# A change to a kernel

A Trainium2 kernel in raw Bass. Each change is traced through the code before it is run; then its result is given, and at the end why.

## The inputs

From the reference program:

~~~python
kernel_name = 'mk_xattn_ffn_d2_seqx_r8_f5d6c7'
~~~

The reference program's inputs, by name, type and shape:

~~~text
x: float32 [16, 100, 256]
ctx_512: float32 [16, 1444, 64]
L0_xattn_Wq: float32 [2048, 256]
L0_xattn_w_kc_q: float32 [16, 128, 192]
L0_xattn_w_kc_kv: float32 [16, 128, 64]
L0_xattn_W_qr: float32 [16, 192, 64]
L0_xattn_W_kr: float32 [16, 64, 64]
L0_xattn_Wo: float32 [256, 2048]
L0_ffn_router_w: float32 [8, 256]
L0_ffn_Wg: float32 [8, 688, 256]
L0_ffn_Wu: float32 [8, 688, 256]
L0_ffn_Wd: float32 [8, 256, 688]
L1_xattn_Wq: float32 [256, 256]
L1_xattn_Wkv_expand: float32 [512, 64]
L1_xattn_Wout: float32 [256, 256]
L1_ffn_gate_w: float32 [16, 256]
L1_ffn_w1: float32 [16, 256, 176]
L1_ffn_w2: float32 [16, 176, 256]
L1_ffn_sw1: float32 [1, 256, 176]
L1_ffn_sw2: float32 [1, 176, 256]
~~~

## The kernel

This version passes the check below. Parts that the changes do not touch are left out, as marked.

~~~python
from contextlib import ExitStack
import concourse.bass as bass
from concourse import mybir
ALU = mybir.AluOpType
ACT = mybir.ActivationFunctionType
F32 = mybir.dt.float32
F32R = mybir.dt.float32r
BF16 = mybir.dt.bfloat16
U32 = mybir.dt.uint32
AX = mybir.AxisListType
P = 128
B, S, D = 16, 100, 256
SK, DC = 1444, 64
H = 16
# ... lines 15 to 19 left out
HALF = DQ // 2
# ... lines 21 to 24 left out
E0, E1 = 8, 16
TOK = 256
TOK1 = P
# ... lines 28 to 34 stand in the diff
        self.banks = ctx.enter_context(nc.psum_tensor("banks", [P, 8, PSUM_COLS], F32))
        self.psum = [self.banks[:, i, :] for i in range(8)]
        self.stats = fixed(ctx, nc, "stats", [S, B, 6])
# ... lines 38 to 40 left out
    def sem(self, name):
        self.sems.append(self.nc.alloc_semaphore(name=name))
        return self.sems[-1]
# ... lines 44 to 47 left out
def fixed(ctx, nc, name, shape, dtype=F32):
    return ctx.enter_context(nc.sbuf_tensor(name, shape, dtype))
def as_f32(ap):
    return ap.bitcast(F32)
def layernorm(core, tag, X, XN, ident, XH, XL, known=0, loads=None, first=None):
    nc, psum = core.nc, core.psum
    with ExitStack() as ctx:
# ... lines 55 to 62 left out
        with nc.Block() as block:
            @block.sync
            def _(sp):
                if loads:
                    loads(sp)
            @block.vector
            def _(v):
# ... lines 70 to 86 left out
                nc.vector.scalar_tensor_tensor(var, diff, 0.25, sq, ALU.mult, ALU.add).then_inc(var_ready, 1)
# ... lines 88 to 94 left out
                for b in range(B):
                    nc.vector.tensor_scalar(XN[:, b, :], X[:, b, :], small[:, 0, b:b + 1], small[:, 3, b:b + 1],
                                            ALU.subtract, ALU.mult).then_inc(xn_ready, 1)
# ... lines 98 to 103 left out
            def _(act):
                act.wait_ge(var_ready, 1)
                nc.scalar.activation(small[:, 2, :], small[:, 1, :], ACT.Sqrt).then_inc(std_ready, 1)
                if first:
                    first[1](act)
                for n in range(NC * KD):
                    c, k = divmod(n, KD)
                    act.wait_ge(turned, n + 1)
                    nc.scalar.activation(XH[:, k, c * CH:(c + 1) * CH], psum[n][:, 0:CH], ACT.Copy).then_inc(hi_ready, 1)
            @block.tensor
            def _(pe):
                if first:
                    first[0](pe)
                for n in range(NC * KD):
                    c, k = divmod(n, KD)
                    pe.wait_ge(xn_ready, (c + 1) * CB)
                    for t in range(CB):
                        last = nc.tensor.transpose(psum[n][:, t * S:(t + 1) * S],
                                                   XN[:, c * CB + t, k * P:(k + 1) * P], ident[0:S, 0:S])
                    last.then_inc(turned, 1)
# ... lines 124 to 133 left out
        self.dram = dram
# ... lines 135 to 144 left out
        dram = self.dram
# ... lines 146 to 151 left out
def fold_weights(core, w, AH, AL, M2, BB):
# ... lines 153 to 160 left out
    with nc.Block() as block:
        @block.tensor
        def _(pe):
            pe.wait_ge(w.in_q, 32)
            for h in range(H):
                if h >= 2:
                    pe.wait_ge(a_lo, h - 1)
                for k in range(KD):
                    last = nc.tensor.matmul(psum[h % 2][:, k * DQ:(k + 1) * DQ], wq[:, h, k * P:(k + 1) * P],
                                            wkq[:, h, :], start=True, stop=True)
                last.then_inc(a_ready, 1)
            pe.wait_ge(w.in_r, 32)
            pe.wait_ge(w.in_o, 32)
            for h in range(H):
                if h >= 2:
                    pe.wait_ge(m_out, h - 1)
                    pe.wait_ge(b_out, h - 1)
                for half in range(2):
                    nc.tensor.matmul(psum[2 + h % 2][0:HALF, half * DC:(half + 1) * DC],
                                     wqr[:, h, half * HALF:(half + 1) * HALF], wkr[:, h, :], start=True, stop=True)
                nc.tensor.matmul(psum[4 + h % 2][0:DC, 0:D], wkv[:, h, :], wo[:, h, :],
                                 start=True, stop=True).then_inc(mb_ready, 1)
        @block.scalar
        def _(act):
            for h in range(H):
                act.wait_ge(a_ready, h + 1)
                nc.scalar.activation(AH[:, :, h, :], psum[h % 2][:, 0:KD * DQ].rearrange("p (k q) -> p k q", k=KD),
                                     ACT.Copy).then_inc(a_hi, 1)
            for h in range(H):
                act.wait_ge(mb_ready, h + 1)
                nc.scalar.activation(BB[(h % 2) * DC:(h % 2 + 1) * DC, h // 2, :], psum[4 + h % 2][0:DC, 0:D],
                                     ACT.Copy).then_inc(b_out, 1)
        @block.vector
        def _(v):
            for h in range(H):
                v.wait_ge(a_hi, h + 1)
                nc.vector.tensor_tensor(AL[:, :, h, :], psum[h % 2][:, 0:KD * DQ].rearrange("p (k q) -> p k q", k=KD),
                                        as_f32(AH[:, :, h, :]), ALU.subtract).then_inc(a_lo, 1)
            for h in range(H):
# ... lines 200 to 208 stand in the diff
        prod = fixed(ctx, nc, "rope_prod", [HALF, 2, 4, CH])
        rot = fixed(ctx, nc, "rotated", [HALF, TURNS, 2, CH])
        out_h = fixed(ctx, nc, "q_out_h", [P, SLOTS, CH], F32R)
        out_l = fixed(ctx, nc, "q_out_l", [P, SLOTS, CH], F32R)
        zeros = fixed(ctx, nc, "zeros", [P, 14, D])
        zeros_set = core.sem("lq_zeros")
        cleared = core.sem("lq_cleared")
# ... lines 216 to 223 left out
        sent = [core.sem(f"lq_sent{i}") for i in range(SLOTS)]
        with nc.Block() as block:
            @block.sync
# ... lines 227 to 234 stand in the diff
                    for j in range(HP):
                        sp.wait_ge(lo_done, c * HP + (BUFS + j + 1))
                        for row, part in enumerate((out_h, out_l)):
                            for o in range(2):
                                sp.dma_start(queries[c * CB:(c + 1) * CB].rearrange("b p h s -> p h b s")[row * DC:(row + 1) * DC, 2 * j + o],
                                             as_f32(part[o * DC:(o + 1) * DC, j % SLOTS, :]).rearrange("p (b s) -> p b s", b=CB)
# ... lines 241 to 247 stand in the diff
                    pe.wait_ge(rot_done, c * H + (BUFS + 2 * j + 2))
                    pe.wait_ge(lo_done, c * HP + (j + 1))
                    for half in range(2):
                        for o in range(2):
                            h = 2 * j + o
                            last = nc.tensor.matmul(psum[4 + j % 2][o * DC:(o + 1) * DC, 0:CH], M2[:, half, h, :],
# ... lines 254 to 256 left out
                for n in range(NC * H):
                    c, h = divmod(n, H)
                    pe.wait_ge(mul_done, n + 1)
                    for half in range(2):
                        last = split_products(nc, psum[2 * (h % 2) + half][0:HALF, 0:CH],
                                              [(AH[:, k, h, half * HALF:(half + 1) * HALF],
                                                AL[:, k, h, half * HALF:(half + 1) * HALF],
                                                XH[:, k, c * CH:(c + 1) * CH], XL[:, k, c * CH:(c + 1) * CH]) for k in range(KD)])
# ... lines 265 to 269 left out
            def _(v):
                v.memset(zeros[:], 0.0).then_inc(zeros_set, 1)
# ... lines 272 to 295 left out
            def _(pool):
                pool.sem_inc(rot_done, BUFS)
                for c in range(NC):
                    for h in range(H):
                        pool.wait_ge(mul_half, c * H + (h + 1))
                        if h % 2 == 0:
                            pool.wait_ge(qq_ready, c * HP + (h // 2 + 1))
                        for half in range(2):
                            if half:
                                pool.wait_ge(mul_done, c * H + (BUFS + h + 1))
                            last = nc.gpsimd.tensor_tensor(rot[:, h % TURNS, half, :], prod[:, h % 2, 2 * half, :],
                                                           prod[:, h % 2, 2 * half + 1, :], ALU.add)
                        last.then_inc(rot_done, 1)
            @block.scalar
            def _(act):
                for c in range(NC):
                    for j in range(HP):
                        act.wait_ge(qq_ready, c * HP + (TURNS // 2 + j + 1))
                        act.wait_ge(sent[j % SLOTS], c * (64 * HP // SLOTS) + (16 + 64 * (j // SLOTS)))
                        nc.scalar.activation(out_h[:, j % SLOTS, :], psum[4 + j % 2][:, 0:CH], ACT.Copy).then_inc(hi_done, 1)
def latent_attention(core, dram, X, ident, queries, recips, BB):
    nc, psum, banks = core.nc, core.psum, core.banks
    BUFS = 3
# ... lines 319 to 337 left out
    with ExitStack() as ctx:
# ... lines 339 to 348 left out
        R = fixed(ctx, nc, "R", [P, EB, 2, CH])
# ... lines 350 to 397 left out
        def query_loads(sp, b, r):
            sp.dma_start(as_f32(QS[r][:, 0:H * S]), queries[b].rearrange("p h s -> p (h s)")).then_inc(q_in[r], 16)
            sp.dma_start(as_f32(QB[r][DC:, 0:H * S]),
                         queries[b].rearrange("p h s -> p (h s)")[0:DC]).then_inc(q_in[r], 16)
# ... lines 402 to 418 left out
        def rotate_part(eng, ops, b, i):
# ... lines 420 to 425 left out
            if i < 4:
                row = i // 2
                ins = ops.tensor_tensor(raw[:, row, half], raw[:, row, half], ropeT[:, row, half], ALU.mult)
            elif i < 6:
                a, z = (i - 4) * DC // 2, (5 - i) * DC // 2
                ins = ops.tensor_tensor(prodk[:, :, a:a + DC // 2], rawk[:, :, z:z + DC // 2],
                                        ropek[:, 1, :, a:a + DC // 2], ALU.mult)
            elif i == 6:
                parts_done(6)
                ins = ops.tensor_tensor(rawk[:], rawk[:], ropek[:, 0], ALU.mult)
            elif i < 9:
                half = slice((i - 7) * KR, (i - 6) * KR)
                parts_done(4)
                ins = ops.tensor_tensor(raw[:, 0, half], raw[:, 0, half], raw[:, 1, half], ALU.add)
            elif i == 9:
                parts_done(7)
                ins = ops.tensor_tensor(KV[r][:], rawk[:], prodk[:], ALU.add)
            else:
# ... lines 444 to 446 left out
                ins = ops.tensor_tensor(KB[r][DC:, half], raw[DC:, 0, half], as_f32(KH[r][DC:, half]), ALU.subtract)
# ... lines 448 to 470 left out
        def turn_max(pe, b):
            pe.wait_ge(nm_ready, b_val(b) + 1)
            nc.tensor.transpose(psum[MISC][0:QT, 0:P], NM[:, :], ident[:, :]).then_inc(turned, 1)
# ... lines 474 to 481 left out
        def reduce_pair(v, b, i):
# ... lines 483 to 486 left out
            nc.vector.tensor_reduce(PM[:, 2 * i:2 * i + n], banks[:, k:k + n, 0:KW], AX.X, ALU.max).then_inc(red_done, 1)
# ... lines 488 to 493 left out
        def sum_even(v, b, n):
# ... lines 495 to 500 left out
            elif t < KT - 1:
                ins = nc.vector.tensor_tensor(acc, acc, tile_of(n, 0), ALU.add)
            else:
                if b is not FIRST:
                    v.wait_ge(sum_done, b_val(b) * 2 + (p - 1))
                ins = nc.vector.tensor_tensor(ES[:, p, 0, :], acc, tile_of(n, 0), ALU.add)
            ins.then_inc(even_sum, 1)
        def sum_odd(pool, b, n):
# ... lines 509 to 519 left out
            nc.gpsimd.tensor_tensor(out, first, tile_of(n, 1), ALU.add).then_inc(odd_sum, 1)
# ... lines 521 to 540 left out
        def divide(v, b):
# ... lines 542 to 544 left out
            nc.vector.tensor_tensor(CT[:].rearrange("p h s -> p (h s)"), CU[b_mod(b)][:].rearrange("p g c -> p (g c)"),
                                    RS[:].rearrange("p h s -> p (h s)"), ALU.mult).then_inc(ct_ready, 1)
# ... lines 547 to 551 left out
        def add_output(v, b):
            v.wait_ge(out_ready, b_val(b) + 2)
            x = X[:, b_val(b), :]
            nc.vector.tensor_tensor(x, psum[MISC][0:S, 0:D], x, ALU.add).then_inc(res_done, 1)
# ... lines 556 to 572 left out
        with nc.Block() as block:
            @block.sync
            def _(sp):
# ... lines 576 to 601 left out
            def _(pool):
                pool.wait_ge(consts, 32)
                pool.wait_ge(pads, BUFS)
                pool.wait_ge(k_ready, 1)
                for i in range(ROT - 1):
                    rotate_part(pool, nc.gpsimd, FIRST + 1, i)
                def step(b, has_next, has_keys):
                    for n in range(NS):
                        sum_odd(pool, b, n)
                        if n in ROT_AT and has_keys:
                            if n == ROT_AT[9]:
                                pool.wait_ge(av_done, b_val(b) * NS + EB)
                            rotate_part(pool, nc.gpsimd, b + 2, ROT_AT.index(n))
                steps(pool, step)
            @block.scalar
            def _(act):
# ... lines 618 to 655 left out
            def _(pe):
# ... lines 657 to 725 left out
            def _(v):
# ... lines 727 to 753 left out
                def step(b, has_next, has_keys):
                    for n in range(NS):
# ... lines 756 to 769 left out
                        if n == 2 * OUT_AT + 2 and b is not FIRST:
# ... lines 771 to 781 left out
class RouterInputs:
    NAMES = ("router", "iota", "steps", "below", "order", "tri")
    def __init__(self, core, ctx, dram, tag, E):
        nc = core.nc
        self.dram, self.tag = dram, tag
        self.router = fixed(ctx, nc, tag + "wr", [P, KD, E])
        self.iota = fixed(ctx, nc, tag + "iota", [S, E])
        self.steps = fixed(ctx, nc, tag + "steps", list(dram[tag + "steps"].shape))
        self.below = fixed(ctx, nc, tag + "below", [S, E, E])
        self.order = fixed(ctx, nc, tag + "order", list(dram[tag + "order"].shape))
        self.tri = fixed(ctx, nc, tag + "tri", [S, S])
        self.tiles_of = (self.router, self.iota, self.steps, self.below, self.order, self.tri)
# ... lines 794 to 797 left out
class Chain:
    def __init__(self, eng, sem):
        self.eng, self.sem, self.done = eng, sem, 0
    def apart(self, ins):
        self.done += 1
        ins.then_inc(self.sem, 1)
    def catch_up(self):
        self.eng.wait_ge(self.sem, self.done)
# ... lines 806 to 812 stand in the diff
    LISTED = inputs.order.shape[1]
    with ExitStack() as ctx:
        iota, below, tri = inputs.iota, inputs.below, inputs.tri
        steps = fixed(ctx, nc, tag + "tok_steps", [S, FULL])
# ... lines 817 to 822 stand in the diff
        sc = fixed(ctx, nc, tag + "sc", [S, B, E])
        top = fixed(ctx, nc, tag + "top", [S, B, 8])
        idx = fixed(ctx, nc, tag + "idx", [S, B, 8], U32)
        idf = fixed(ctx, nc, tag + "idf", [S, B, 8])
        one = fixed(ctx, nc, tag + "one", [S, B, E])
        two = fixed(ctx, nc, tag + "two", [S, B, E])
        both = fixed(ctx, nc, tag + "both", [S, B + 1, E], BF16)
        place = fixed(ctx, nc, tag + "place", [S, B, E])
        over = fixed(ctx, nc, tag + "over", [S, E, FULL])
        used = fixed(ctx, nc, tag + "used", [S, E])
        before = fixed(ctx, nc, tag + "before", [S, E, E])
# ... lines 834 to 845 left out
        chosen = core.sem(tag + "chosen")
        ranked = core.sem(tag + "ranked")
# ... lines 848 to 853 stand in the diff
                pe.wait_ge(parts, 1)
                for c in range(NC):
                    cols = slice(c * CH, (c + 1) * CH)
                    todo = [(w[:, k, :], x[:, k, cols]) for k in range(KD) for x in (XH, XL) for w in (WH, WL)]
                    for n, (lhs, rhs) in enumerate(todo):
                        last = nc.tensor.matmul(psum[2 + c][:, 0:CH], lhs, rhs, start=n == 0, stop=n == len(todo) - 1)
                    last.then_inc(flat_ready, 1)
                for b in range(B):
                    if b % CB == 0:
                        pe.wait_ge(flat_in, b // CB + 1)
                    last = nc.tensor.transpose(psum[0][0:S, b * E:(b + 1) * E], flat[:, b * S:(b + 1) * S], ident[0:E, 0:E])
                last.then_inc(scores, 1)
                pe.wait_ge(chosen, 1)
                nc.tensor.matmul(psum[1][0:S, 0:(B + 1) * E], trib[:], both[:].rearrange("p b e -> p (b e)"),
                                 start=True, stop=False)
                for b in range(B):
                    later = B - b
# ... lines 871 to 876 stand in the diff
                    act.wait_ge(flat_ready, c + 1)
                    nc.scalar.activation(flat[:, c * CH:(c + 1) * CH], psum[2 + c][0:E, 0:CH], ACT.Copy).then_inc(flat_in, 1)
                if grouped:
                    act.wait_ge(scores, 1)
                    nc.scalar.activation(sc[:].rearrange("p b e -> p (b e)"), psum[0][0:S, 0:B * E],
                                         ACT.Sigmoid).then_inc(given, 1)
                else:
                    act.wait_ge(asked, 1)
                    nc.scalar.activation(w[:, 1, :], w[:, 0, :], ACT.Exp).then_inc(given, 1)
            @block.vector
            def _(v):
# ... lines 888 to 891 left out
                v.wait_ge(inputs.loaded, 16 * len(inputs.NAMES))
                do(vec.tensor_copy(WH[:, :, 0:E], inputs.router[:]))
                vec.tensor_tensor(WL[:, :, 0:E], inputs.router[:], as_f32(WH[:, :, 0:E]), ALU.subtract).then_inc(parts, 1)
                vec.tensor_scalar(steps[:], inputs.order[:, 0:FULL], float(tok), None, ALU.mult)
# ... lines 896 to 901 stand in the diff
                do(vec.memset(both[:, B:, :], 0.0))
                if grouped:
# ... lines 904 to 906 left out
                    for n, (i, j) in enumerate(pairs):
                        do.apart(vec.tensor_tensor(sums[:, :, :, n], g[:, :, :, i], g[:, :, :, j], ALU.add))
                    do.catch_up()
                    do(vec.tensor_reduce(gs[:], sums[:], AX.X, ALU.max))
                    for i in range(G):
                        this = gs[:, :, i:i + 1]
                        if i:
                            do.apart(vec.tensor_tensor(ahead[:, :, i, 0:i], gs[:, :, 0:i], this.to_broadcast([S, B, i]), ALU.is_ge))
                        if i + 1 < G:
                            do.apart(vec.tensor_tensor(ahead[:, :, i, i + 1:], gs[:, :, i + 1:],
                                                       this.to_broadcast([S, B, G - 1 - i]), ALU.is_gt))
                    do.catch_up()
                    do(vec.tensor_reduce(rank[:], ahead[:], AX.X, ALU.add))
                    do(vec.tensor_scalar(rank[:], rank[:], 2.0, None, ALU.is_lt))
                    for i in range(G):
                        do.apart(vec.tensor_tensor(g[:, :, :, i], g[:, :, :, i], rank[:], ALU.mult))
# ... lines 923 to 926 left out
                for b in range(B):
                    do.apart(vec.max(top[:, b, :], sc[:, b, :]))
                do.catch_up()
                for b in range(B):
                    do.apart(vec.max_index(idx[:, b, :], top[:, b, :], sc[:, b, :]))
                do.catch_up()
                do(vec.tensor_copy(idf[:], idx[:]))
                for n, hot in enumerate((one, two)):
                    do.apart(vec.tensor_tensor(hot[:], iota[:].rearrange("p (o e) -> p o e", o=1).to_broadcast([S, B, E]),
                                         idf[:, :, n:n + 1].to_broadcast([S, B, E]), ALU.is_equal))
                do.catch_up()
                vec.tensor_tensor(both[:, 0:B, :], one[:], two[:], ALU.add).then_inc(chosen, 1)
# ... lines 939 to 974 left out
def experts(core, dram, tag, X, XN, ident, slots, w, tile_expert, rows_in, rows_out, E, NU, TR, NT, tiles, first_tile, BUFS,
            finish):
    nc, psum = core.nc, core.psum
    I = TR * NT
    HT = TOK // P
# ... lines 980 to 982 left out
    RING = 4
    LOOPS, REST = divmod(tiles - max(first_tile, 1), BUFS)
    assert REST >= 1 and max(first_tile - 1, 0) % BUFS == 0 and BUFS * NT % HB == 0 and YB + BUFS <= 8
    with ExitStack() as ctx:
# ... lines 987 to 992 left out
        xg = [fixed(ctx, nc, f"{tag}xg{u}", [P, HT, D]) for u in range(BUFS)]
        xh = [fixed(ctx, nc, f"{tag}xh{u}", [P, KD, TOK], F32R) for u in range(BUFS)]
        xl = [fixed(ctx, nc, f"{tag}xl{u}", [P, KD, TOK], F32R) for u in range(BUFS)]
        ys = [fixed(ctx, nc, f"{tag}ys{u}", [P, HT, D]) for u in range(BUFS)]
# ... lines 997 to 1000 left out
        back = fixed(ctx, nc, tag + "back", [S, RING, 2, D])
        shared = fixed(ctx, nc, tag + "shared", [S, B, D]) if first_tile else None
        scattered = core.sem(tag + "scattered")
        w_in = [core.sem(f"{tag}w_in{u}") for u in range(BUFS)]
        x_in = [core.sem(f"{tag}x_in{u}") for u in range(BUFS)]
# ... lines 1006 to 1017 left out
        y_done = core.sem(tag + "y")
        stored = [core.sem(f"{tag}stored{u}") for u in range(BUFS)]
        back_in = [core.sem(f"{tag}back{i}") for i in range(RING)]
# ... lines 1021 to 1023 left out
        def steps(eng, body):
# ... lines 1025 to 1029 left out
            base = max(first_tile, 1)
# ... lines 1031 to 1040 left out
        with nc.Block() as block:
            @block.sync
            def _(sp):
# ... lines 1044 to 1057 left out
                def load_rows(k, u):
                    sp.wait_ge(turned, k + 1)
                    sp.dma_start(xg[u][:], rows_in[bass.ts(k, TOK)].rearrange("(j p) d -> p j d", p=P)).then_inc(x_in[u], 16)
                def store(k, u):
                    sp.wait_ge(y_done, k + (BUFS + 1))
                    sp.dma_start(rows_out[bass.ts(k, TOK)].rearrange("(j p) d -> p j d", p=P), ys[u][:]).then_inc(stored[u], 16)
# ... lines 1064 to 1067 left out
                for k in range(HEAD):
                    if k >= BUFS:
                        load_weights(k, k % BUFS)
                    if k == first_tile:
                        sp.wait_ge(scattered, 16 * 2 * B)
# ... lines 1073 to 1086 left out
                if first_tile:
                    sp.dma_start(shared[:], rows_out[0:B * S].rearrange("(b s) d -> s b d", b=B)).then_inc(shared_in, 16)
# ... lines 1089 to 1092 left out
            def _(pool):
                def scatter(i):
                    n, b = divmod(i, B)
                    pool.indirect_dma_start(rows_in[:, :], bass.IndirectOffsetOnAxis(slots[:, n, b:b + 1], 0),
                                            XN[:, b, :], None).then_inc(scattered, 16)
                SHARE = -(-2 * B // max(first_tile - 3, 1))
                for k in range(first_tile):
                    for i in range(SHARE * k, min(SHARE * (k + 1), 2 * B)):
                        scatter(i)
                if not first_tile:
                    for i in range(2 * B):
                        scatter(i)
                for u, s in enumerate(stored):
                    pool.wait_ge(s, 16 * (1 + len(range(u, tiles, BUFS))))
                for b in range(B):
                    if b >= RING:
                        pool.wait_ge(added, b - RING + 1)
                    for n in range(2):
                        pool.indirect_dma_start(back[:, b % RING, n, :], None, rows_out[0:tiles * TOK, :],
                                                bass.IndirectOffsetOnAxis(slots[:, n, b:b + 1], 0)).then_inc(back_in[b % RING], 16)
            @block.tensor
            def _(pe):
                pe.sem_inc(down_done, BUFS * NT)
                pe.sem_inc(turned, BUFS)
                def turn(k, u, m):
                    pe.wait_ge(x_in[u], m * 16 + 16)
# ... lines 1119 to 1136 left out
                def down(k, u, t):
                    pe.wait_ge(hl_ready, k * NT + (HB + t + 1))
                    pe.wait_ge(dl_ready, k * NT + (BUFS * NT + t + 1))
                    if t == 0:
                        pe.wait_ge(y_done, k + 1)
# ... lines 1142 to 1163 left out
            def _(act):
# ... lines 1165 to 1217 left out
            def _(v):
# ... lines 1219 to 1222 left out
                v.sem_inc(y_done, BUFS)
# ... lines 1224 to 1228 left out
                def weights_low(k, u, part):
                    v.wait_ge(w_hi, k * (KD + 1) + (part + 1))
                    ins = nc.vector.tensor_tensor(UL[u][:, part], stage_u[u][:, part], as_f32(UH[u][:, part]), ALU.subtract)
# ... lines 1232 to 1237 left out
                def sums_out(k, u, m):
                    v.wait_ge(down_done, k * NT + (BUFS * NT + NT))
                    v.wait_ge(stored[u], m * 16 + 16)
                    nc.vector.tensor_copy(ys[u][:].rearrange("p j d -> p (j d)"), psum[YB + u][:, 0:HT * D]).then_inc(y_done, 1)
                def step(k, u, m):
                    def hidden(t):
# ... lines 1244 to 1246 left out
                        nc.vector.tensor_tensor(HF[:, b, :], psum[b][0:TR, TOK:2 * TOK], G[:, b, :], ALU.mult).then_inc(h_ready, 1)
# ... lines 1248 to 1281 left out
                if first_tile:
                    v.wait_ge(shared_in, 16)
                    nc.vector.tensor_tensor(X[:], X[:], shared[:], ALU.add).then_inc(first_in, 1)
                    v.wait_ge(first_in, 1)
                for b in range(B):
                    v.wait_ge(back_in[b % RING], 32 * (b // RING + 1))
                    for n in range(2):
                        ins = nc.vector.scalar_tensor_tensor(X[:, b, :], back[:, b % RING, n, :], w[:, 2 + n, b:b + 1],
                                                             X[:, b, :], ALU.mult, ALU.add)
# ... lines 1291 to 1296 left out
def gated_moe(core, dram, X, ident, rows_in, rows_out):
    nc = core.nc
    tag, tiles = "m0_", most_tiles(E0)
    with ExitStack() as ctx:
        XN = fixed(ctx, nc, tag + "XN", [S, B, D])
        slots = fixed(ctx, nc, tag + "slots", [S, 2, B], U32)
        w = fixed(ctx, nc, tag + "w", [S, 4, B])
        tile_expert = fixed(ctx, nc, tag + "tile_expert", [S, tiles], U32)
        with ExitStack() as stage:
            XH = fixed(stage, nc, tag + "XH", [P, KD, B * S], F32R)
            XL = fixed(stage, nc, tag + "XL", [P, KD, B * S], F32R)
            inputs = RouterInputs(core, stage, dram, tag, E0)
            layernorm(core, tag + "ln_", X, XN, ident, XH, XL, B - 1, inputs.load)
            route(core, inputs, tag, ident, XH, XL, E0, slots, w, tile_expert, tiles, TOK, False)
        experts(core, dram, tag, X, XN, ident, slots, w, tile_expert, rows_in, rows_out, E0, 2, 116, 6, tiles, 0, 2, None)
class GroupedWeights:
    I, TR, NT = 176, 88, 2
    def __init__(self, core, ctx, dram):
        nc = core.nc
        self.dram = dram
        self.up = fixed(ctx, nc, "m1_up", [P, E1 + 1, KD, self.I])
        self.down = fixed(ctx, nc, "m1_down", [self.TR, E1 + 1, self.NT, D])
        self.loaded = nc.alloc_semaphore(name="m1_weights")
    def load(self, sp):
        sp.dma_start(self.up[:].rearrange("p e k i -> p e (k i)"),
# ... lines 1322 to 1332 stand in the diff
        XH = fixed(ctx, nc, tag + "XH", [P, KD, B * S], F32R)
        XL = fixed(ctx, nc, tag + "XL", [P, KD, B * S], F32R)
# ... lines 1335 to 1343 stand in the diff
    UP, XB, HB, TB, YB = 0, 0, 2, 4, 6
    NU = NC * NT
    PAIRS = B // 2
    with ExitStack() as ctx:
# ... lines 1348 to 1354 stand in the diff
        ys = fixed(ctx, nc, "g_ys", [P, BUFS, D])
        back = fixed(ctx, nc, "g_back", [S, RING, 2, D])
        scattered = core.sem("g_scattered")
# ... lines 1358 to 1360 left out
        s_hid = core.sem("g_shid")
        s_down = core.sem("g_sdown")
# ... lines 1363 to 1368 stand in the diff
        hid_turned = core.sem("g_hidturned")
        ht_ready = core.sem("g_ht")
        down_done = core.sem("g_down")
        y_done = core.sem("g_y")
        stored = [core.sem(f"g_stored{u}") for u in range(BUFS)]
        back_in = [core.sem(f"g_back{b}") for b in range(B)]
# ... lines 1375 to 1377 left out
        with nc.Block() as block:
            @block.sync
            def _(sp):
# ... lines 1381 to 1400 stand in the diff
                sp.wait_ge(written, 16 * B)
            @block.gpsimd
# ... lines 1403 to 1416 stand in the diff
                pe.wait_ge(split_lo, KD)
                for n in range(NU):
# ... lines 1419 to 1422 left out
                    split_products(nc, psum[UP + n % 4][0:TR, 0:CH],
                                   [(SH[:, q, part], SL[:, q, part], XH[:, q, cols], XL[:, q, cols])
                                    for q in range(KD)]).then_inc(s_up, 1)
                for m in range(PAIRS):
# ... lines 1427 to 1429 left out
                    for j in range(2):
                        b = 2 * m + j
                        for t in range(NT):
                            last = nc.tensor.matmul(psum[YB + m % 2][0:S, j * D:(j + 1) * D], hidden[:, t, b * S:(b + 1) * S],
                                                    DW[:, E1, t, :], start=t == 0 and j == 0, stop=t == NT - 1 and j == 1)
                    last.then_inc(s_down, 1)
                def turn(k):
                    pe.wait_ge(x_in[k % BUFS], 16 * (k // BUFS + 1))
                    if k >= 2:
                        pe.wait_ge(xt_ready, k - 1)
                    for q in range(KD):
                        last = nc.tensor.transpose(psum[XB + k % 2][:, q * P:(q + 1) * P], xg[:, k % BUFS, q * P:(q + 1) * P],
                                                   ident[:, :])
                    last.then_inc(turned, 1)
                def expert_of(k):
                    return bass.ds(pe.value_load(tile_expert[0:1, k:k + 1], min_val=0, max_val=E1 - 1), 1)
# ... lines 1446 to 1461 left out
                def down(k, e):
                    pe.wait_ge(ht_ready, k + 1)
                    if k >= 2:
                        pe.wait_ge(y_done, k - 1)
# ... lines 1466 to 1483 left out
            def _(act):
                act.wait_ge(weights.loaded, 32)
                for q in range(KD):
                    nc.scalar.activation(SH[:, q], UW[:, E1, q], ACT.Copy).then_inc(split_hi, 1)
# ... lines 1488 to 1497 left out
                def hidden_out(k):
# ... lines 1499 to 1501 left out
                    nc.scalar.activation(ht[:, k % 2].rearrange("p t n -> p (t n)"), psum[TB + k % 2][0:TR, 0:NT * TOK1],
# ... lines 1503 to 1509 left out
            def _(v):
                for q in range(KD):
                    v.wait_ge(split_hi, q + 1)
                    nc.vector.tensor_tensor(SL[:, q], UW[:, E1, q], as_f32(SH[:, q]), ALU.subtract).then_inc(split_lo, 1)
                for m in range(PAIRS):
                    v.wait_ge(s_down, m + 1)
                    rows = X[:, 2 * m:2 * m + 2, :].rearrange("p b d -> p (b d)")
                    nc.vector.tensor_tensor(rows, rows, psum[YB + m % 2][0:S, 0:2 * D], ALU.add).then_inc(s_added, 1)
                def turned_out(k):
                    v.wait_ge(turned, k + 1)
# ... lines 1520 to 1525 stand in the diff
                        v.wait_ge(stored[k % BUFS], 16 * (k // BUFS))
                    nc.vector.tensor_copy(ys[:, k % BUFS, :], psum[YB + k % 2][:, 0:D]).then_inc(y_done, 1)
                turned_out(0)
                for k in range(tiles + 2):
                    if k + 1 < tiles:
                        turned_out(k + 1)
                    if k >= 2:
# ... lines 1533 to 1539 stand in the diff
                        ins.then_inc(added if n else first_in, 1)
                        if not n:
                            v.wait_ge(first_in, b + 1)
def causal_attention(core, dram, X, ident, later):
    nc, psum = core.nc, core.psum
    HT = H // KD
    SCALE = HD ** -0.5
    with ExitStack() as ctx:
        XH = fixed(ctx, nc, "XH_c", [P, KD, B * S], F32R)
        XL = fixed(ctx, nc, "XL_c", [P, KD, B * S], F32R)
# ... lines 1550 to 1585 left out
        with ExitStack() as stage:
            XN = fixed(stage, nc, "XN_c", [S, B, D])
# ... lines 1588 to 1594 left out
        tiles = [("v", b, 0) for b in range(B)] + [("q", k, c) for c in range(NC) for k in range(KD)]
# ... lines 1596 to 1600 left out
        with nc.Block() as block:
            @block.tensor
            def _(pe):
                for n, (kind, k, c) in enumerate(tiles):
                    if n >= 8:
                        pe.wait_ge(moved_v if n % 2 else moved_a, (n - 8) // 2 + 1)
                    if n == B:
                        pe.wait_ge(parts, 1)
                    out = psum[n % 8]
                    cols = slice(c * CH, (c + 1) * CH)
                    if kind == "q":
                        last = split_products(nc, out[:, 0:CH], [(wqh[:, j, k * P:(k + 1) * P], wql[:, j, k * P:(k + 1) * P],
                                                                  XH[:, j, cols], XL[:, j, cols]) for j in range(KD)])
                    else:
                        last = nc.tensor.matmul(out[0:S, 0:D], lat[:, k * S:(k + 1) * S], wv[:], start=True, stop=True)
                    last.then_inc(proj, 1)
            @block.scalar
            def _(act):
                for n in range(0, len(tiles), 2):
                    act.wait_ge(proj, n + 1)
                    nc.scalar.activation(*place(n), ACT.Copy).then_inc(moved_a, 1)
            @block.vector
            def _(v):
                do = Chain(v, chain)
                v.wait_ge(loaded, 16 * 4)
                do(nc.vector.tensor_copy(wqh[:], wq[:]))
                nc.vector.tensor_tensor(wql[:], wq[:], as_f32(wqh[:]), ALU.subtract).then_inc(parts, 1)
                nc.vector.tensor_copy(maskb[:], mask[:])
                nc.vector.tensor_copy(identb[:], ident[0:S, 0:S])
                for n in range(1, len(tiles), 2):
                    v.wait_ge(proj, n + 1)
                    nc.vector.tensor_copy(*place(n)).then_inc(moved_v, 1)
# ... lines 1633 to 1670 left out
        with nc.Block() as block:
            @block.tensor
            def _(pe):
# ... lines 1674 to 1733 left out
            def _(act):
# ... lines 1735 to 1764 left out
            def _(v):
                def operands(i, u):
# ... lines 1767 to 1771 left out
                    nc.vector.tensor_copy(qb[u][:], QT[:, u, bass.ts(i, S)]).then_inc(ops_ready, 1)
                def maxima(i, u):
# ... lines 1774 to 1782 left out
                    nc.vector.tensor_scalar(nmax[u][:, 1, :], nmax[u][:, 0, :], -SCALE, None, ALU.mult).then_inc(neg_ready, 1)
# ... lines 1784 to 1789 left out
                def step(i, w):
# ... lines 1791 to 1807 left out
                    if has(i, 2, B + 1):
                        v.wait_ge(y_ready, i)
                        nc.vector.tensor_tensor(X[:, i - 2, :], psum[LB][0:S, 0:D], X[:, i - 2, :], ALU.add).then_inc(x_done, 1)
                    if has(i, 1, B):
# ... lines 1812 to 1819 left out
                        nc.vector.tensor_tensor(O[:].rearrange("p (h d) -> p h d", h=H),
                                                psum[OB][0:S, 0:D].rearrange("p (h d) -> p h d", h=H),
                                                rsum[:].rearrange("p (h o) -> p h o", o=1).to_broadcast([S, H, HD]),
                                                ALU.mult).then_inc(on_ready, 1)
                steps(v, step)
def model(nc, dram, out):
    with ExitStack() as ctx:
        core = Core(nc, ctx)
        X = fixed(ctx, nc, "X", [S, B, D])
        ident = fixed(ctx, nc, "ident", [P, P])
        loaded = core.sem("loaded")
        queries = nc.dram_tensor("queries", (B, P, H, S), F32).ap()
# ... lines 1832 to 1837 stand in the diff
                sp.dma_start(X[:], dram["x"].rearrange("b s d -> s b d")).then_inc(loaded, 16)
                sp.dma_start(ident[:], dram["ident"]).then_inc(loaded, 16)
                sp.wait_ge(loaded, 32)
        with ExitStack() as layer:
            BB = fixed(layer, nc, "BB", [P, H // 2, D])
            with ExitStack() as stage:
                XH = fixed(stage, nc, "XH_a", [P, KD, B * S], F32R)
                XL = fixed(stage, nc, "XL_a", [P, KD, B * S], F32R)
                AH = fixed(stage, nc, "AH", [P, KD, H, DQ], F32R)
                AL = fixed(stage, nc, "AL", [P, KD, H, DQ], F32R)
                M2 = fixed(stage, nc, "M2", [HALF, 2, H, DC])
                with ExitStack() as norm:
                    XN = fixed(norm, nc, "XN_a", [S, B, D])
# ... lines 1851 to 1863 stand in the diff
    f = np.arange(length, dtype=np.float32)[:, None] * inv.astype(np.float32)[None, :]
    return np.repeat(np.sin(f), 2, axis=-1), np.repeat(np.cos(f), 2, axis=-1)
def layouts(inputs):
    import numpy as np
    a = {k: np.asarray(v) for k, v in inputs.items()}
    T = np.ascontiguousarray
    out = {
# ... lines 1871 to 1877 left out
        "ident": np.eye(P, dtype=np.float32),
# ... lines 1879 to 1885 left out
    padded = np.zeros((B, SKP, DC), np.float32)
# ... lines 1887 to 1892 left out
    table = np.zeros((2, SKP, DC), np.float32)
    table[0, :SK], table[1, :SK] = cos, sin
    out["rope_k"] = T(table.reshape(2, KT, P, DC).transpose(2, 0, 1, 3))
    ones = np.zeros((P, KT, 2), np.float32)
# ... lines 1897 to 1905 left out
    E, I, NI, TR = 8, 688, 696, 116
# ... lines 1907 to 1922 left out
    E, I, TR = 16, 176, 88
# ... lines 1924 to 1935 left out
    out[tag + "order"] = every(np.arange(tiles))
    out[tag + "tri"] = np.triu(np.ones((S, S), np.float32), 1)
def kernel(**inputs):
# ... lines 1939 to 1943 left out
    arrays, dram = {}, {}
    for name, a in layouts(inputs).items():
        a = _np.ascontiguousarray(a)
        arrays[f"in_{name}"] = a
        dram[name] = nc.dram_tensor(f"in_{name}", a.shape, _mybir.dt.from_np(a.dtype), kind="ExternalInput").ap()
# ... lines 1949 to 1952 left out
~~~

## The check

Each version is built for the chip and then run in the instruction-level simulator with its race detector on. The run must end, and the outputs must be finite and agree with the reference within bounds. A version can fail by a data race, a semaphore race, a deadlock, NaN or inf, wrong values, a read of memory that it has not written, or a refusal by the build. The simulator fills memory that was never written with NaN and refuses most reads of bytes that still belong to an earlier tile.

## Change 1, to the kernel above

~~~diff
--- before.py
+++ after.py
@@ -28,7 +28,9 @@
 PSUM_COLS = 512
 def most_tiles(experts, tok=TOK):
     return (2 * B * S + experts * (tok - 1)) // tok
-ROWS = TOK * (-(-B * S // TOK) + most_tiles(E1))
+ROWS = TOK * most_tiles(E0)
+ROWS1 = TOK1 * most_tiles(E1, TOK1)
+DW1 = D + 1
 class Core:
     def __init__(self, nc, ctx):
         self.nc, self.ctx = nc, ctx
@@ -200,9 +202,10 @@
                 v.wait_ge(mb_ready, h + 1)
                 nc.vector.tensor_copy(M2[:, :, h, :],
                                       psum[2 + h % 2][0:HALF, 0:2 * DC].rearrange("p (a c) -> p a c", a=2)).then_inc(m_out, 1)
-def latent_queries(core, dram, XH, XL, AH, AL, M2, queries, rows_in):
+def latent_queries(core, dram, XH, XL, AH, AL, M2, queries, rows_in, tagged_rows):
     nc, psum = core.nc, core.psum
     SLOTS, BUFS, TURNS = 2, 2, 4
+    CLEAR = ROWS1 // P * DW1 // 4
     HP = H // 2
     with ExitStack() as ctx:
         rope = fixed(ctx, nc, "rope_q", [HALF, 4, S])
@@ -227,8 +230,11 @@
             def _(sp):
                 sp.dma_start(rope[:], dram["rope_q"]).then_inc(rope_in, 16)
                 sp.wait_ge(zeros_set, 1)
-                for r in range(0, ROWS // P, 14):
-                    sp.dma_start(rows_in[r * P:(r + 14) * P].rearrange("(p j) d -> p j d", p=P), zeros[:]).then_inc(cleared, 16)
+                for r in range(0, ROWS // P, 10):
+                    sp.dma_start(rows_in[r * P:(r + 10) * P].rearrange("(p j) d -> p j d", p=P), zeros[:, 0:10]).then_inc(cleared, 16)
+                tagged = tagged_rows.rearrange("(p j) d -> p (j d)", p=P)
+                for r in range(0, tagged.shape[1], CLEAR):
+                    sp.dma_start(tagged[:, r:r + CLEAR], zeros[:].rearrange("p j d -> p (j d)")[:, 0:CLEAR]).then_inc(cleared, 16)
                 for s in sent:
                     sp.sem_inc(s, 16)
                 for c in range(NC):
@@ -241,7 +247,7 @@
                                              ).then_inc(sent[j % SLOTS], 16)
                 for s in sent:
                     sp.wait_ge(s, 16 + 64 * NC * HP // SLOTS)
-                sp.wait_ge(cleared, 16 * (ROWS // P // 14))
+                sp.wait_ge(cleared, 16 * (ROWS // P // 10 + ROWS1 // P * DW1 // CLEAR))
             @block.tensor
             def _(pe):
                 def narrow(c, j):
@@ -806,7 +812,7 @@
     def __call__(self, ins):
         self.apart(ins)
         self.catch_up()
-def route(core, inputs, tag, ident, XH, XL, E, slots, w, tile_expert, tiles, tok, grouped):
+def route(core, inputs, tag, ident, XH, XL, E, slots, w, tile_expert, tiles, tok, grouped, tagged=None):
     nc, psum = core.nc, core.psum
     G = 4
     FULL = -(-B * S // tok)
@@ -817,6 +823,8 @@
         order = fixed(ctx, nc, tag + "tok_order", [S, tiles])
         WH = fixed(ctx, nc, tag + "wrh", [P, KD, P], F32R)
         WL = fixed(ctx, nc, tag + "wrl", [P, KD, P], F32R)
+        behind = fixed(ctx, nc, tag + "behind", [S, 1])
+        tokens = fixed(ctx, nc, tag + "tokens", [S, 2 * B])
         flat = fixed(ctx, nc, tag + "flat", [E, B * S])
         trib = fixed(ctx, nc, tag + "trib", [S, S], BF16)
         onesb = fixed(ctx, nc, tag + "onesb", [S, S], BF16)
@@ -848,6 +856,7 @@
         chain = core.sem(tag + "chain")
         asked = core.sem(tag + "asked")
         given = core.sem(tag + "given")
+        copied = core.sem(tag + "copied")
         with nc.Block() as block:
             @block.tensor
             def _(pe):
@@ -871,6 +880,12 @@
                     last = nc.tensor.matmul(psum[1][0:S, (b + 1) * E:(B + 1) * E], onesb[:],
                                             both[:, b:b + 1, :].to_broadcast([S, later, E]), start=False, stop=b == B - 1)
                 last.then_inc(ranked, 1)
+            @block.gpsimd
+            def _(pool):
+                if tagged is not None:
+                    for b in range(B):
+                        nc.gpsimd.tensor_copy(tagged[:, 1, b, 0:D], tagged[:, 0, b, 0:D]).then_inc(copied, 1)
+                    pool.wait_ge(copied, B)
             @block.scalar
             def _(act):
                 for c in range(NC):
@@ -896,6 +911,13 @@
                 vec.tensor_copy(order[:, 0:min(tiles, LISTED)], inputs.order[:, 0:min(tiles, LISTED)])
                 if tiles > LISTED:
                     vec.tensor_scalar(order[:, LISTED:], inputs.order[:, 0:tiles - LISTED], float(LISTED), None, ALU.add)
+                if tagged is not None:
+                    do(vec.tensor_reduce(behind[:], tri[:], AX.X, ALU.add))
+                    do(vec.tensor_scalar(behind[:], behind[:], -1.0, float(S), ALU.mult, ALU.add))
+                    do(vec.tensor_scalar(tokens[:], inputs.order[:, 0:2 * B], float(S), None, ALU.mult))
+                    for n in range(2):
+                        do.apart(vec.tensor_scalar(tagged[:, n, :, D:],
+                                                   tokens[:, n * B:(n + 1) * B].rearrange("p (b o) -> p b o", o=1), behind[:], None, ALU.add))
                 vec.tensor_copy(trib[:], tri[:])
                 vec.memset(onesb[:], 1.0)
                 vec.memset(ahead[:], 0.0)
@@ -1322,11 +1344,12 @@
                      self.dram["m1_up"].rearrange("e p k n i -> p e (k n i)")).then_inc(self.loaded, 16)
         sp.dma_start(self.down[:].rearrange("p e t d -> p e (t d)"),
                      self.dram["m1_down"].rearrange("e p t d -> p e (t d)")).then_inc(self.loaded, 16)
-def grouped_moe(core, dram, X, ident, rows_in, rows_out, weights, out):
+def grouped_moe(core, dram, X, ident, tagged_rows, results, weights, out):
     nc = core.nc
     tag, tiles = "m1_", most_tiles(E1, TOK1)
     with ExitStack() as ctx:
-        XN = fixed(ctx, nc, tag + "XN", [S, B, D])
+        tagged = fixed(ctx, nc, tag + "tagged", [S, 2, B, DW1])
+        XN = tagged[:, 0, :, 0:D]
         slots = fixed(ctx, nc, tag + "slots", [S, 2, B], U32)
         w = fixed(ctx, nc, tag + "w", [S, 4, B])
         tile_expert = fixed(ctx, nc, tag + "tile_expert", [S, tiles], U32)
@@ -1335,9 +1358,9 @@
         with ExitStack() as stage:
             inputs = RouterInputs(core, stage, dram, tag, E1)
             layernorm(core, tag + "ln_", X, XN, ident, XH, XL, B - 1, inputs.load)
-            route(core, inputs, tag, ident, XH, XL, E1, slots, w, tile_expert, tiles, TOK1, True)
-        grouped_experts(core, X, XN, XH, XL, ident, slots, w, tile_expert, rows_in, rows_out, weights, tiles, out)
-def grouped_experts(core, X, XN, XH, XL, ident, slots, w, tile_expert, rows_in, rows_out, weights, tiles, out):
+            route(core, inputs, tag, ident, XH, XL, E1, slots, w, tile_expert, tiles, TOK1, True, tagged)
+        grouped_experts(core, X, tagged, XH, XL, ident, slots, w, tile_expert, tagged_rows, results, weights, tiles, out)
+def grouped_experts(core, X, tagged, XH, XL, ident, slots, w, tile_expert, tagged_rows, results, weights, tiles, out):
     nc, psum, banks = core.nc, core.psum, core.banks
     UW, DW, I, TR, NT = weights.up, weights.down, weights.I, weights.TR, weights.NT
     BUFS, RING = 4, B
@@ -1348,7 +1371,8 @@
         SH = fixed(ctx, nc, "g_SH", [P, KD, I], F32R)
         SL = fixed(ctx, nc, "g_SL", [P, KD, I], F32R)
         hidden = fixed(ctx, nc, "g_hidden", [TR, NT, B * S])
-        xg = fixed(ctx, nc, "g_xg", [P, BUFS, D])
+        xg = fixed(ctx, nc, "g_xg", [P, BUFS, DW1])
+        token = fixed(ctx, nc, "g_token", [P, BUFS, 1], U32)
         xt = fixed(ctx, nc, "g_xt", [P, 2, KD, TOK1])
         hid = fixed(ctx, nc, "g_hid", [P, 2, I])
         ht = fixed(ctx, nc, "g_ht", [TR, 2, NT, TOK1])
@@ -1363,6 +1387,7 @@
         s_added = core.sem("g_sadded")
         x_in = [core.sem(f"g_xin{u}") for u in range(BUFS)]
         turned = core.sem("g_turned")
+        token_ready = core.sem("g_token")
         xt_ready = core.sem("g_xt")
         up_ready = core.sem("g_up")
         hid_ready = core.sem("g_hid")
@@ -1381,20 +1406,18 @@
                 def load(k):
                     if k >= BUFS:
                         sp.wait_ge(turned, k - BUFS + 1)
-                    sp.dma_start(xg[:, k % BUFS, :], rows_in[k * TOK1:(k + 1) * TOK1]).then_inc(x_in[k % BUFS], 16)
-                def store(k):
-                    sp.wait_ge(y_done, k + 1)
-                    sp.dma_start(rows_out[k * TOK1:(k + 1) * TOK1], ys[:, k % BUFS, :]).then_inc(stored[k % BUFS], 16)
+                        sp.wait_ge(token_ready, k - BUFS + 1)
+                    sp.dma_start(xg[:, k % BUFS, :], tagged_rows[k * TOK1:(k + 1) * TOK1]).then_inc(x_in[k % BUFS], 16)
                 sp.wait_ge(scattered, 16 * 2 * B)
                 for k in range(BUFS - 1):
                     load(k)
                 for k in range(tiles):
                     if k + BUFS - 1 < tiles:
                         load(k + BUFS - 1)
-                    if k >= 3:
-                        store(k - 3)
-                for k in range(tiles - 3, tiles):
-                    store(k)
+                for u in range(BUFS):
+                    sp.wait_ge(stored[u], 16 * len(range(u, tiles, BUFS)))
+                for b in range(B):
+                    sp.dma_start(back[:, b], results[1:].rearrange("(n b s) d -> b s n d", n=2, b=B)[b]).then_inc(back_in[b], 16)
                 for b in range(B):
                     sp.wait_ge(added, b + 1)
                     sp.dma_start(out[b], X[:, b, :]).then_inc(written, 16)
@@ -1403,14 +1426,13 @@
             def _(pool):
                 for b in range(B):
                     for n in range(2):
-                        pool.indirect_dma_start(rows_in[:, :], bass.IndirectOffsetOnAxis(slots[:, n, b:b + 1], 0),
-                                                XN[:, b, :], None).then_inc(scattered, 16)
-                for u in range(BUFS):
-                    pool.wait_ge(stored[u], 16 * len(range(u, tiles, BUFS)))
-                for b in range(B):
-                    for n in range(2):
-                        pool.indirect_dma_start(back[:, b, n, :], None, rows_out[0:tiles * TOK1, :],
-                                                bass.IndirectOffsetOnAxis(slots[:, n, b:b + 1], 0)).then_inc(back_in[b], 16)
+                        pool.indirect_dma_start(tagged_rows[:, :], bass.IndirectOffsetOnAxis(slots[:, n, b:b + 1], 0),
+                                                tagged[:, n, b, :], None).then_inc(scattered, 16)
+                for k in range(tiles):
+                    pool.wait_ge(y_done, k + 1)
+                    pool.wait_ge(token_ready, k + 1)
+                    pool.indirect_dma_start(results[:, :], bass.IndirectOffsetOnAxis(token[:, k % BUFS, :], 0),
+                                            ys[:, k % BUFS, :], None).then_inc(stored[k % BUFS], 16)
             @block.tensor
             def _(pe):
                 pe.wait_ge(weights.loaded, 32)
@@ -1520,6 +1542,9 @@
                     if k >= 2:
                         v.wait_ge(up_ready, k - 1)
                     nc.vector.tensor_copy(xt[:, k % 2].rearrange("p q n -> p (q n)"), psum[XB + k % 2][:, 0:KD * TOK1]).then_inc(xt_ready, 1)
+                    if k >= BUFS:
+                        v.wait_ge(stored[k % BUFS], 16 * (k // BUFS))
+                    nc.vector.tensor_copy(token[:, k % BUFS, :], xg[:, k % BUFS, D:]).then_inc(token_ready, 1)
                 def results_out(k):
                     v.wait_ge(down_done, k + 1)
                     if k >= BUFS:
@@ -1533,7 +1558,7 @@
                         results_out(k - 2)
                 v.wait_ge(s_added, PAIRS)
                 for b in range(B):
-                    v.wait_ge(back_in[b], 32)
+                    v.wait_ge(back_in[b], 16)
                     for n in range(2):
                         ins = nc.vector.scalar_tensor_tensor(X[:, b, :], back[:, b, n, :], w[:, 2 + n, b:b + 1],
                                                              X[:, b, :], ALU.mult, ALU.add)
@@ -1832,6 +1857,8 @@
         recips = nc.dram_tensor("recips", (B, H, S), F32).ap()
         rows_in = nc.dram_tensor("rows_in", (ROWS, D), F32).ap()
         rows_out = nc.dram_tensor("rows_out", (ROWS, D), F32).ap()
+        tagged_rows = nc.dram_tensor("tagged_rows", (ROWS1, DW1), F32).ap()
+        results = nc.dram_tensor("results", (1 + 2 * B * S, D), F32).ap()
         with nc.Block() as block:
             @block.sync
             def _(sp):
@@ -1851,13 +1878,13 @@
                     weights = FoldInputs(core, norm, dram)
                     layernorm(core, "ln0_", X, XN, ident, XH, XL, 0, weights.load)
                     fold_weights(core, weights, AH, AL, M2, BB)
-                latent_queries(core, dram, XH, XL, AH, AL, M2, queries, rows_in)
+                latent_queries(core, dram, XH, XL, AH, AL, M2, queries, rows_in, tagged_rows)
             latent_attention(core, dram, X, ident, queries, recips, BB)
         core.release()
         gated_moe(core, dram, X, ident, rows_in, rows_out)
         grouped = GroupedWeights(core, ctx, dram)
         causal_attention(core, dram, X, ident, grouped.load)
-        grouped_moe(core, dram, X, ident, rows_in, rows_out, grouped, out)
+        grouped_moe(core, dram, X, ident, tagged_rows, results, grouped, out)
 def rope_tables(length, dim):
     import numpy as np
     inv = (np.float32(1.0) / np.power(np.float32(10000.0), np.arange(0, dim, 2, dtype=np.float32) / np.float32(dim)))
~~~

### Trace

1. Hunks in order.
- `ROWS`, `ROWS1`, `DW1`: DRAM sizes.
- `latent_queries`: `CLEAR`, four clears of `rows_in`, new clears of `tagged_rows`, the `cleared` total.
- `route`: `behind`, `tokens`, semaphore `copied`, a Pool block that copies, and tags written on Vector.
- `GroupedWeights` neighbourhood: `tagged` [S,2,B,257], with `XN` as a view of it.
- `grouped_experts`: `xg` widened, `token` U32, `token_ready`. SP loads, final waits and plain `back` loads.
- Pool: scatters from `tagged`, then a scatter of `ys` into `results`.
- Vector: token copy, and `back_in` wait 16.
- `model`: `tagged_rows`, `results`, call arguments.

2. Sizes. `most_tiles(8,256)` = (3200+2040)//256 = 20, so ROWS = 5120. `most_tiles(16,128)` = (3200+2032)//128 = 40, so ROWS1 = 5120. Does `gated_moe` exceed `rows_in` or `rows_out`? Its last tile ends at 20*256 = 5120, and it passes `first_tile` 0, so there are no shared rows. It fits exactly.

3. Clearing. ROWS//P = 40, so r = 0, 10, 20, 30, each [128,10,256] from `zeros[:, 0:10]`. `CLEAR` = 40*257//4 = 2570. The tagged view is [128,10280], so r = 0, 2570, 5140, 7710 covers it with no tail. The source needs 2570 of 14*256 = 3584 elements. `cleared` receives 8*16 = 128 and the wait is 16*(4+4) = 128. Every byte of `tagged_rows` is zero before the stage ends.

4. Tag values. `tri` is `np.triu(..., 1)`, so row s sums to 99-s along X. Times -1 plus 100 gives s+1. `tokens` is 100*i for i = n*16+b, so the tag is 1+100*(16n+b)+s. First 1, middle (n=1, b=0, s=0) 1601, last 3200. `results` has 3201 rows, so the bound holds and row 0 is left for padding. The `do(...)` calls wait after each dependent op. The two tag writes are `apart`, touch disjoint bytes, and are covered by the later `do(vec.memset(both...))`.

5. Is `inputs.order[:, 0:2 * B]` inside its tensor? It needs LISTED >= 32. The `tiles` expression behind `every(np.arange(tiles))` is left out. The branch `if tiles > LISTED` with tiles = 40 allows 28 or 35. The old `ROWS`, 7+28 = 35 tiles, is compatible with 35 but does not prove it. This stays an open risk of a refused build.

6. Pool copies in `route`. They read `tagged[:, 0, b, 0:D]`, written by `layernorm` under the name `XN` in an earlier block, and write `tagged[:, 1, b, 0:D]`. The Vector tags go to column 256 only, so the bytes are disjoint. `pool.wait_ge(copied, B)` matches 16 increments. All operands are in SBUF, legal for GpSimd, and no copy reads another copy's output. `XN` is now a strided view; the printed uses index `XN[:, b, :]` or columns of it, while some `layernorm` lines are left out.

7. Space in `grouped_experts`, bytes per partition. X 16384, ident 512, up 17*2*176*4 = 23936, down 34816, tagged 32896, XH and XL 25600: 134144. slots, w and tile_expert: 128+256+160 = 544. SH and SL 2816, hidden 12800, xg 4112, token 16, xt 2048, hid 1408, ht 2048, ys 4096, back 32768: 62112. The sum is 196800. The Trainium skill's SBUF page gives about 208 KiB usable, 212992, leaving about 16 KB for small fixed tiles such as `stats`. It fits.

8. First scatters and loads. `tagged[:, n, b, :]` is [100,257] against rows of 257. 32 scatters give 512, and SP waits `16 * 2 * B` = 512. Loads 0, 1, 2 run free, then load(3). load(4) reuses xg slot 0 after `turned` >= 1 and `token_ready` >= 1, covering both readers of slot 0. load(39) waits for 36 on each. The new Vector reader sees landed data because it comes after `v.wait_ge(turned, k + 1)`, and PE turned tile k only after `x_in`.

9. Token slots and a possible cycle. Does turned_out(4) block the results that scatter 0 needs? Vector order: turned_out(0); k=0 turned_out(1); k=1 turned_out(2); k=2 turned_out(3), results_out(0); k=3 turned_out(4), which waits `stored[0]` >= 16. Scatter 0 needs `y_done` 1 and `token_ready` 1, both already issued at k=2. Middle: turned_out(20) at k=19 waits `stored[0]` >= 80, scatter 16, whose result was issued at k=18. Last: turned_out(39) at k=38 waits `stored[3]` >= 144, scatter 35, issued at k=37. No cycle. Slot reuse of both `token` and `ys` follows scatter k-4.

10. Semaphores. Scatter k+4 is issued only after `y_done` k+5, and Vector waited for `stored[k%4]` before that write, so each `stored` semaphore has one DMA in flight. Totals are 10*16 = 160 and SP waits `16 * len(range(u, 40, 4))` = 160. Each `back_in[b]` gets one DMA, 16, matching the new wait.

11. Index dtype and reads back. `tensor_copy` from F32 to U32 is a cast of integers up to 3200, exact in fp32. `results[1:]` split as (n b s) gives row 1+1600n+100b+s, equal to the tag in step 4. The source [100,2,256] matches `back[:, b]`. All 3200 rows are written once, provided slots are distinct as before, and SP waits for every scatter before loading.

12. Row 0 of `results`. Padding rows carry tag 0, so one scatter may name row 0 many times, and the scatters of tiles k and k+1 may both write it with no wait between them; only k and k+4 are ordered. The Trainium skill's DMA page says duplicate destinations keep one writer's data and that nothing orders DMAs across engines. No one reads row 0, since SP takes `results[1:]`, so no output value depends on the winner. As a race report it is not settled. The passing 32 scatters into `rows_in[:, :]` are unordered too, so the whole declared destination is evidently not treated as written by each; but those have distinct rows, and a row-exact detector would see an overlap here.

13. Removed code. The old stores and gathers went with their waits; nothing else read grouped `rows_out`. `added` and `written` keep their counts.

14. Weighing. No certain fault was found. The possible ones are the row-0 writes, seen only by a row-exact detector, and the unseen width of `inputs.order`, which would be met first at build. The riskiest new access is the `token` and `ys` reuse under an in-flight scatter, closed by `v.wait_ge(stored[k % BUFS], 16 * (k // BUFS))`. The forecast is a pass, with a data race on row 0 as the main alternative.

Verdict before the run: it passes the check (chance of passing: 62 in 100).

### Result

The version failed with a data race.

~~~text
RaceCondition: Single-core race (core 0)
WRITE(results) without proper synchronization with prior op WRITE(results) that updates g_stored0 to 160, but this WRITE only waited on g_stored0 >= 144. Both are SDMA packets (numbered per (queue, engine) ring, over the whole run, in the order their producers registered them): prior is packets on SWDGE queue 0 (qPoolDynamic) engines 0,1,2,3,4,5,6,7,8,9,10,11,12,13,14,15 (#132 on engine 0); current is packets on SWDGE queue 0 (qPoolDynamic) engines 0,1,2,3,4,5,6,7,8,9,10,11,12,13,14,15 (#133 on engine 0): the two DMAs spray these bytes over their engines differently (or the simulator does not  [cut]
Prior Instruction I-18654 :  PL DMACopy out=[dt.float32@results_set:[[256, 3201], [1, 256]]] in=[dt.float32@g_ys_set:[[1024, 128], [1, 256]], dt.uint32@g_token_set:[[4, 128], [1, 1]], R[Pool_last_index_18652]] queue=qPoolDynamic mode=Copy oob_is_err=True cce_op=AluOpType.bypass single_packet=False ant_dge_precooked=False  update:S[g_stored0]+=16
Current Instruction I-18659 :  PL DMACopy out=[dt.float32@results_set:[[256, 3201], [1, 256]]] in=[dt.float32@g_ys_set+256:[[1024, 128], [1, 256]], dt.uint32@g_token_set+1:[[4, 128], [1, 1]], R[Pool_last_index_18657]] queue=qPoolDynamic mode=Copy oob_is_err=True cce_op=AluOpType.bypass single_packet=False ant_dge_precooked=False  update:S[g_stored1]+=16
~~~

## Trying a fix

Step 12 found it: `g_stored0` to 160 is scatter 36's increment, while scatter 37, on `g_stored1`, is ordered only behind 144, scatter 32. Both write `results`, row 0 being the shared padding target. The message is cut. Each scatter needs its predecessor's full count before issue.

~~~diff
--- before.py
+++ after.py
@@ -1432,4 +1432,6 @@
                     pool.wait_ge(y_done, k + 1)
                     pool.wait_ge(token_ready, k + 1)
+                    if k:
+                        pool.wait_ge(stored[(k - 1) % BUFS], 16 * ((k - 1) // BUFS + 1))
                     pool.indirect_dma_start(results[:, :], bass.IndirectOffsetOnAxis(token[:, k % BUFS, :], 0),
                                             ys[:, k % BUFS, :], None).then_inc(stored[k % BUFS], 16)
~~~

Scatter 1 now waits `stored[0]` >= 16, scatter 37 waits `stored[0]` >= 160 and scatter 39 waits `stored[2]` >= 160, so no two scatters are in flight together. Each wait concerns a DMA already issued, so no cycle arises, and totals stay 160. Remaining risks are repeated row 0 indices inside one scatter, which no wait can order, and the reads back from `results`, perhaps not yet checked. A pass is likely. Chance of passing: 87 in 100.

The patched version passed the check.

The run confirms that ordering the scatters ends the race; the patched version was not run on a chip. The patch cures the fault. What it gives up is overlap among the scatters of tiles 36 to 39. Repeats of row 0 inside one scatter stay as they were.

The try's "ordered only behind 144, scatter 32" is false: `turned_out(39)` waits for scatter 35 before `results_out(36)`, so scatter 37 follows 35 too.

## Why change 1 failed

Step 12 and the try have the shared padding row right, but not which scatters lack order. Up to tile 36, Vector supplies it: in one pass of its loop `turned_out(k + 1)` waits for scatter k-3 before `results_out(k - 2)` releases the next one. From `k` = 39 on there is no `turned_out`, so nothing orders the scatters of tiles 36 to 39 against each other. The patch's new waits add order only there; for earlier tiles they repeat what Vector's waits imply.

The rule comes from the message and the Trainium skill's DMA page: two DMAs that write the same bytes need a completion wait between them. Before the change, each store wrote its own 128 rows of `rows_out`, so no such wait was needed.

On a chip, SP reads only `results[1:]`, and real tags 1..3200 are distinct, so whichever write wins row 0 changes no output. By the code only the checker objects; not run on a chip.

The trace in hindsight. Step 12 found the right kind of access, two scatters that both write row 0, but its ordering claim, "the scatters of tiles k and k+1 may both write it with no wait between them; only k and k+4 are ordered", is false for most tiles. By the Vector order that step 9 lists, scatter k+1 follows scatter k for every k up to 35. It called the race report "not settled", and step 14 weighed it below a pass. What it left open was whether the detector compares the rows that each scatter writes. The check fails on two unordered DMA writes to the same memory, whatever is read later.

Step 12 also held the decisive comparison. The passing unordered scatters into `rows_in[:, :]` have distinct rows, so they show only that the whole declared output is not compared. Step 3 had established zero tags, and 40 tiles of 128 rows hold 5120 rows for 3200 assignments, so 1920 rows are padding, spread over at least 15 tiles. The race needs padding in two of the last four tiles.

Step 5's doubt about `inputs.order` proved empty: the build accepted the slice, and the patched version passed. The space sum of step 7 and the slot counts of step 9 recount correctly.

To carry over. When padding rows of several indirect scatters are sent to one dump row, check that the scatters are ordered by a completion wait, down to the last tiles of the loop, or that each padding row has its own destination; that nobody reads the dump row protects the outputs but not the race check.
